# A change to a kernel

A Trainium2 kernel in Tile for eight cores. Each change is traced through the code before it is run; then its result is given, and at the end why.

## The inputs

From the reference program:

~~~python
kernel_name = 'mk_conv_preact_d1_conv_nchw256_e681e6'
_drawn_inputs = setup_float32
def setup_float32(seed: int = 0):
    np.random.seed(seed)
    _w = jnp.asarray
    def _rec_inputs():
        import jax
        import jax.numpy as jnp
        _gk = jax.random.key(0)
        x = 1.508e-05 + 1 * jax.random.normal(jax.random.fold_in(_gk, 1), (4, 256, 256, 256), jnp.float32)
        return x
    x = _rec_inputs()
    def _L0_conv_setup():
        import jax, jax.numpy as jnp
        import numpy as np
        N = 4
        C = 256
        H = 256
        W = 256
        P = 32
        W_GRAD = 0.5
        W_ACT = 0.5
        PROP = 0.5
        def _grad_mag(x):
            n, c, h, w = x.shape
            xf = x.reshape(n * c, 1, h, w)
            gx = jnp.array([[[[-1.0, 0.0, 1.0]]]], dtype=x.dtype)
            gy = jnp.array([[[[-1.0], [0.0], [1.0]]]], dtype=x.dtype)
            dn = ('NCHW', 'OIHW', 'NCHW')
            ex = jax.lax.conv_general_dilated(xf, gx, (1, 1), ((0, 0), (1, 1)), dimension_numbers=dn)
            ey = jax.lax.conv_general_dilated(xf, gy, (1, 1), ((1, 1), (0, 0)), dimension_numbers=dn)
            return (jnp.abs(ex) + jnp.abs(ey)).reshape(n, c, h, w)
        key = jax.random.key(0)
        x = jax.random.normal(key, (N, C, H, W), dtype=jnp.float32)
        return {'x': x}
    _L0_conv_all = _L0_conv_setup()
    _L0_conv_in = {k: v for k, v in _L0_conv_all.items() if k in ()}
    del _L0_conv_all
    return {
        "x": x,
    }
def setup_float32(seed=0):
    import zlib
    import numpy as np
    out = dict(_drawn_inputs(seed))
    spreads = {}
    factors = {}
    for name, (base, spread) in spreads.items():
        noise = np.random.default_rng([zlib.crc32(name.encode()), seed]).standard_normal(out[name].shape)
        drawn = base * np.exp(spread * noise) if base else spread * noise
        out[name] = jnp.asarray(drawn.astype(out[name].dtype))
    for name, factor in factors.items():
        out[name] = (out[name] * factor).astype(out[name].dtype)
    return out
def setup_inputs():
    return {k: jnp.asarray(v).astype(jnp.bfloat16) for k, v in setup_float32(0).items()}
~~~

## The kernel

This version passes the check below.

~~~python
from contextlib import ExitStack
import numpy as np
from concourse import mybir, bass
from concourse.libnrt import get_dma_mask_from_physical, PhysicalAddress, logical_to_physical_core_id
BF = mybir.dt.bfloat16
F32 = mybir.dt.float32
OP = mybir.AluOpType
AF = mybir.ActivationFunctionType
AX = mybir.AxisListType
ET = mybir.EngineType
N, C, H, W = 4, 256, 256, 256
NCORE = 8
SLOTS = 4
NB = 5
STEPS = 16 * N
NWARM = 12
NEL = 8 * H * W
TINY = -1e-37
def input_shard_spec():
    return {}
def _consts():
    p = np.arange(128)
    c, hs = p // 16, p % 16
    h2, c2, pr2 = p // 64, (p // 8) % 8, p % 8
    cols = {}
    m64 = np.arange(64)
    pair = ((c[:, None] == m64 // 8) & ((hs // 2)[:, None] == m64 % 8)).astype(np.float32)
    cols["pair"] = pair
    cols["pos"] = 0.5 * pair
    cols["neg"] = -0.5 * pair
    cols["sht"] = ((p[:, None] == p[None, :] - 1) & (hs[None, :] != 0)).astype(np.float32)
    cols["shb"] = ((p[:, None] == p[None, :] + 1) & (hs[None, :] != 15)).astype(np.float32)
    nb1 = sum(v.shape[1] for v in cols.values())
    for h in range(2):
        cols[f"exp{h}"] = (
            (h2[:, None] == h) & (c2[:, None] == c[None, :]) & (pr2[:, None] == (hs // 2)[None, :])
        ).astype(np.float32)
    cols["idx"] = np.broadcast_to(np.arange(256, dtype=np.float32), (128, 256)).copy()
    nb = sum(v.shape[1] for v in cols.values())
    cols["edge"] = np.stack([hs == 0, hs == 15], 1).astype(np.float32)
    cols["dsel"] = ((h2 * 8 + c2)[:, None] == np.arange(16)[None, :]).astype(np.float32)
    cols["prsel"] = (pr2[:, None] == np.arange(8)[None, :]).astype(np.float32)
    cols["rep8"] = ((p[:, None] < 8) & (p[:, None] == pr2[None, :])).astype(np.float32)
    eye = np.eye(128, dtype=np.float32)
    cols["i25"], cols["ihp"], cols["ihn"] = -2.5 * eye, 0.5 * eye, -0.5 * eye
    k8 = np.arange(8)
    cols["cvec"] = np.broadcast_to(1024.0 + 32.0 * ((k8 == 0) | (k8 == 7)), (128, 8)).astype(np.float32)
    off, o = {}, 0
    for k, v in cols.items():
        off[k] = (o, o + v.shape[1])
        o += v.shape[1]
    arr = np.concatenate(list(cols.values()), 1).astype(np.float32)
    cab = np.zeros((8, 128, 2), np.float32)
    for r in range(8):
        for q in range(2):
            cab[r, :, q] = 32 * r + 16 * q + 8 * h2 + c2
    return arr, off, nb1, nb, cab
def kernel(tc, ins, outs):
    nc = tc.nc
    x, out = ins["x"], outs[0]
    groups = [list(range(8))]
    arr, off, nb1, nb, cab = _consts()
    bfa = arr[:, :nb].astype(mybir.dt.np(BF))
    cbt = nc.inline_tensor(np.ascontiguousarray(bfa[:, :nb1]), name="cbt")
    cbt2 = nc.inline_tensor(np.ascontiguousarray(bfa[:, nb1:]), name="cbt2")
    cft = nc.inline_tensor(np.ascontiguousarray(arr[:, nb:]), name="cft")
    cabt = nc.inline_tensor(cab, name="cabt")
    pid = nc.sync.partition_id()
    with ExitStack() as es:
        P = lambda name, bufs: es.enter_context(tc.sbuf_pool(name=name, bufs=bufs))
        PS = lambda name, bufs: es.enter_context(tc.psum_pool(name=name, bufs=bufs))
        cp = P("cp", 1)
        mp = P("mp", 2)
        gp_ = P("gp", 1)
        sp = P("sp", 2)
        kp = P("kp", 2)
        psA, psX, psM = PS("psA", 2), PS("psX", 4), PS("psM", 2)
        es.enter_context(tc.manual_schedule())
        X = [[cp.tile([128, 16, W], BF, name=f"x{b}{s}") for s in range(SLOTS)] for b in range(2)]
        recv = [cp.tile([128, 7, 4 * W], BF, name=f"recv{b}") for b in range(NB)]
        every = [cp.tile([8, NCORE, 256], F32, name=f"every{b}") for b in range(2)]
        cc = es.enter_context(tc.collective(
            replica_groups=groups, sems=2 * NB + N + 3 + 1 + 2 * SLOTS,
            shared_outs=[t[:] for t in recv + every + X[0] + X[1]]))
        slots = list(cc.sems)
        take = lambda k: [slots.pop(0) for _ in range(k)]
        data, cred, exs, sent, csent, fed = take(NB), take(NB), take(N), take(3), take(1)[0], take(2 * SLOTS)
        def load(n, s):
            xt = X[n % 2][s]
            nc.sync.dma_start(
                out=xt[:].rearrange("p r w -> p (r w)"),
                in_=x[n, bass.ds(pid * 32 + 8 * s, 8)].rearrange("c (hs r) w -> (c hs) (r w)", r=16),
                cond=None if n < 2 else (pid != 0),
            )
            return xt
        junk = cp.tile([128, 16 * W], BF, name="junk")
        nc.gpsimd.memset(junk[:, 0:512], 1.0)
        inv = cp.tile([128, 128], F32, name="inv")
        nc.gpsimd.memset(inv[:], 1.0 / NEL)
        warm = cp.tile([128, 1], F32, name="warm")
        nc.scalar.activation(warm[:], inv[:, 0:1], AF.Sqrt)
        cb = cp.tile([128, nb1], BF, name="cb")
        nc.scalar.dma_start(out=cb[:], in_=cbt[:, :])
        xts = {0: [load(0, s) for s in range(4)]}
        cf = cp.tile([128, arr.shape[1] - nb], F32, name="cf")
        nc.sync.dma_start(out=cf[:], in_=cft[:, :])
        xts[1] = [load(1, s) for s in range(2)]
        cb2 = cp.tile([128, nb - nb1], BF, name="cb2")
        nc.sync.dma_start(out=cb2[:], in_=cbt2[:, :])
        cabs = cp.tile([128, 2], F32, name="cabs")
        nc.sync.dma_start(out=cabs[:], in_=cabt[bass.ds(pid, 1), :, :].rearrange("a p q -> (a p) q"))
        xts[1] += [load(1, s) for s in range(2, 4)]
        B = lambda k: cb[:, off[k][0]:off[k][1]] if off[k][1] <= nb1 else cb2[:, off[k][0] - nb1:off[k][1] - nb1]
        Fc = lambda k: cf[:, off[k][0] - nb:off[k][1] - nb]
        wps = psX.tile([128, 2, W], F32, name="X")
        for i in range(NWARM):
            nc.tensor.matmul(wps[0:64], junk[:, 0:64], junk[:, 0:512], start=True, stop=True)
        tie = cp.tile([128, 2, 256], BF, name="tie")
        sums = []
        for q in range(2):
            t = cp.tile([128, 4], F32, name=f"sums{q}")
            nc.gpsimd.memset(t[:], 0.0)
            sums.append(t)
        def mmseq(seq):
            for o, wk, r, st, sp_ in seq:
                nc.tensor.matmul(o, B(wk), r, start=st, stop=sp_, skip_group_check=True)
        def zipped(a, b):
            r = []
            for i in range(max(len(a), len(b))):
                r += a[i:i + 1] + b[i:i + 1]
            mmseq(r)
        def scores(n):
            st = {"sv": []}
            mine = kp.tile([8, 2, 128], F32, name="mine")
            pr = []
            for q in range(2):
                pr.append(dict(
                    acc=psA.tile([128, 2, W], F32, name="acc"), xs=[None, None],
                    xsb=kp.tile([128, 2, W], F32, name="xsb"), sums=sums[q]))
            half = lambda s: (64 * (s % 2), 64 * (s % 2) + 64)
            def sq(s):
                nc.scalar.activation(junk[:], xts[n][s][:].rearrange("p r w -> p (r w)"), AF.Square,
                                     accum_out=pr[s // 2]["sums"][:, 2 + s % 2:3 + s % 2])
            def xc(s):
                lo, hi = half(s)
                d = pr[s // 2]
                nc.scalar.activation(d["xsb"][lo:hi], d["xs"][s % 2][lo:hi], AF.Copy, accum_out=d["sums"][lo:hi, s % 2:s % 2 + 1])
            def xs_mm(s):
                lo, hi = half(s)
                t = psX.tile([128, 2, W], F32, name="X")
                pr[s // 2]["xs"][s % 2] = t
                return [(t[lo:hi], "pair", xts[n][s][:, 2 * j:2 * j + 2, :], j == 0, j == 7) for j in range(8)]
            def mx(s):
                xt = xts[n][s]
                t = mp.tile([128, 16, W], BF, name="m")
                nc.vector.tensor_tensor(t[:, :, 0:254], xt[:, :, 0:254], xt[:, :, 2:256], OP.max)
                lo, hi = half(s)
                A = pr[s // 2]["acc"][lo:hi]
                return [(A[:, :, 1:255], "pair", t[:, 2 * j:2 * j + 2, 0:254], j == 0, False) for j in range(8)]
            def my(s):
                xt = xts[n][s]
                t = mp.tile([128, 16, W], BF, name="m")
                nc.vector.tensor_tensor(t[:, 1:15, :], xt[:, 0:14, :], xt[:, 2:16, :], OP.max)
                lo, hi = half(s)
                A = pr[s // 2]["acc"][lo:hi]
                return [(A, "pair", t[:, 1 + 2 * j:3 + 2 * j, :], False, False) for j in range(7)]
            def stats_mm(q):
                d = pr[q]
                stp = psM.tile([128, 512], F32, name="psm")
                nc.tensor.matmul(stp[:, 0:4], inv[:], d["sums"][:], start=True, stop=True)
                d["stp"] = stp
            def stats(q):
                d = pr[q]
                mv = kp.tile([128, 4], F32, name="mv")
                nc.vector.tensor_copy(mv[:], d["stp"][:, 0:4])
                em = kp.tile([128, 2, 2], F32, name="em")
                nc.vector.tensor_tensor(em[:], mv[:, 0:2].unsqueeze(2).broadcast_to([128, 2, 2]),
                                        Fc("edge").unsqueeze(1).broadcast_to([128, 2, 2]), OP.mult)
                nv = kp.tile([128, 2], F32, name="nv")
                nc.vector.tensor_tensor(nv[:], mv[:, 0:2], mv[:, 0:2], OP.mult)
                nc.vector.tensor_tensor(nv[:], mv[:, 2:4], nv[:], OP.subtract)
                nc.vector.tensor_scalar(nv[:], nv[:], 0.0, 1e-5, OP.max, OP.add)
                d["mv"], d["em"], d["nv"] = mv, em, nv
            def shift(s):
                shp = psM.tile([128, 512], F32, name="psm")
                xt = xts[n][s]
                nc.tensor.matmul(shp[:, 0:256], B("sht"), xt[:, 15, :], start=True, stop=True)
                nc.tensor.matmul(shp[:, 256:512], B("shb"), xt[:, 0, :], start=True, stop=True)
                return shp
            def halo(s, shp):
                d = pr[s // 2]
                hal = sp.tile([128, 2, W], BF, name="hal")
                for e in range(2):
                    nc.scalar.activation(hal[:, e, :], shp[:, 256 * e:256 * e + 256], AF.Identity,
                                         bias=d["em"][:, s % 2, e:e + 1])
                return hal
            def sqrt(q):
                d = pr[q]
                sd = kp.tile([128, 2], F32, name="sd")
                nc.scalar.activation(sd[:], d["nv"][:], AF.Sqrt)
                d["sd"] = sd
            def ed(s, hal):
                xt = xts[n][s]
                t = sp.tile([128, 2, W], BF, name="ed")
                nc.vector.tensor_tensor(t[:], hal[:], xt[:, 1:15:13, :], OP.max)
                lo, hi = half(s)
                A = pr[s // 2]["acc"][lo:hi]
                return [(A, "pair", t[:], False, False), (A, "pos", xt[:, 0:16:15, :], False, False),
                        (A, "neg", hal[:], False, False)]
            def mm(s):
                xt = xts[n][s]
                t = mp.tile([128, 16, W], BF, name="m")
                nc.vector.tensor_scalar(t[:], xt[:], pr[s // 2]["mv"][:, s % 2:s % 2 + 1], None, OP.max)
                lo, hi = half(s)
                A = pr[s // 2]["acc"][lo:hi]
                return ([(A, "pair", t[:, 2 * j:2 * j + 2, :], False, False) for j in range(8)]
                        + [(A[:, :, 0:256:255], "pair", t[:, 2 * j:2 * j + 2, 1:255:253], False, j == 7) for j in range(8)])
            def patch_sums(q):
                A, xsb = pr[q]["acc"], pr[q]["xsb"]
                blk = lambda t: t[:].rearrange("p a (k w) -> p a k w", k=8)
                for o, wk, r in (
                    (A[:], "i25", xsb[:]),
                    (blk(A)[:, :, :, 0:32:31], "ihp", blk(xsb)[:, :, :, 0:32:31]),
                    (A[:, :, 32:225:32], "ihn", xsb[:, :, 31:224:32]),
                    (A[:, :, 31:224:32], "ihn", xsb[:, :, 32:225:32]),
                ):
                    nc.tensor.matmul(o, Fc(wk), r, start=False, stop=False, skip_group_check=True)
            def pretail(q):
                d = pr[q]
                mv = d["mv"]
                sv = kp.tile([128, 2, 4], F32, name=f"sv{q}")
                m16 = sp.tile([128, 2], BF, name="m16")
                nc.vector.tensor_copy(m16[:], mv[:, 0:2])
                nc.vector.reciprocal(sv[:, :, 0], d["sd"][:])
                nc.vector.scalar_tensor_tensor(sv[:, :, 1], mv[:, 0:2], -1.0, sv[:, :, 0], OP.mult, OP.mult)
                nc.vector.scalar_tensor_tensor(sv[:, :, 2], m16[:], -1.0, sv[:, :, 0], OP.mult, OP.mult)
                nc.vector.tensor_scalar(sv[:, :, 3], sv[:, :, 0], 2.0, None, OP.mult)
                st["sv"].append(sv)
                mP = kp.tile([128, 2], F32, name="mP")
                for h in range(2):
                    nc.vector.tensor_copy(mP[64 * h:64 * h + 64, :], sv[64 * h:64 * h + 64, h, 2:4])
                t1 = kp.tile([128, 8], F32, name="t1")
                nc.vector.tensor_scalar(t1[:], Fc("cvec"), mP[:, 0:1], None, OP.mult)
                d["t1"], d["mP"] = t1, mP
            def tail(q):
                d = pr[q]
                r1 = sp.tile([128, 8], F32, name="r1")
                nc.vector.tensor_reduce(r1[:], d["acc"][:].rearrange("p a (k w) -> p k a w", k=8), AX.XY, OP.add)
                S = kp.tile([128, 8], F32, name=f"S{q}")
                nc.vector.scalar_tensor_tensor(S[:], r1[:], d["mP"][:, 1:2], d["t1"][:], OP.mult, OP.add)
                st[f"S{q}"] = S
                rd = sp.tile([128, 16, 8], F32, name="rd")
                nc.vector.tensor_tensor(
                    rd[:], S[:].unsqueeze(1).broadcast_to([128, 16, 8]),
                    Fc("dsel").unsqueeze(2).broadcast_to([128, 16, 8]), OP.mult)
                gp = psM.tile([128, 512], F32, name="psm")
                nc.tensor.matmul(gp[0:8, 0:128], Fc("prsel"), rd[:].rearrange("p a b -> p (a b)"), start=True, stop=True)
                nc.scalar.copy(mine[:, q, :], gp[0:8, 0:128])
            sq(0)
            mmseq(xs_mm(0))
            xc(0)
            mmseq(mx(0))
            g = my(0)
            sq(1)
            zipped(xs_mm(1), g)
            xc(1)
            g = mx(1)
            sq(2)
            zipped(xs_mm(2), g)
            mmseq(my(1))
            stats_mm(0)
            sh0, sh1 = shift(0), shift(1)
            g = mx(2)
            stats(0)
            hal0, hal1 = halo(0, sh0), halo(1, sh1)
            sqrt(0)
            xc(2)
            sq(3)
            zipped(xs_mm(3), g)
            xc(3)
            mmseq(my(2))
            patch_sums(0)
            g = ed(0, hal0)
            mmseq(g + mm(0))
            g = ed(1, hal1)
            mmseq(g + mm(1))
            pretail(0)
            stats_mm(1)
            sh2, sh3 = shift(2), shift(3)
            mmseq(mx(3))
            stats(1)
            hal2, hal3 = halo(2, sh2), halo(3, sh3)
            sqrt(1)
            mmseq(my(3))
            patch_sums(1)
            if n == 0:
                for q in range(2):
                    nc.vector.tensor_scalar(tie[:, q, :], B("idx"), cabs[:, q:q + 1], TINY, OP.is_lt, OP.mult)
            g = ed(2, hal2)
            mmseq(g + mm(2))
            g = ed(3, hal3)
            mmseq(g + mm(3))
            pretail(1)
            tail(0)
            tail(1)
            if n == 0:
                for i in range(NWARM):
                    wp = psX.tile([128, 2, W], F32, name="X") if i == 0 else wp
                    nc.tensor.matmul(wp[0:64], junk[:, 0:64], junk[:, 0:512], start=True, stop=True)
            st["mine"] = mine
            return st
        def exchange(n, st):
            ev = every[n % 2]
            inc = cc.remote_dma_broadcast_einops(
                ev[:], st["mine"][:].rearrange("p a b -> p (a b)"), remote_sem=exs[n], repeat="R p f -> S p R f")
            cc.wait_inc(exs[n], inc, acquire=[ev[:]])
            st["every"] = ev
        def apply(n, st):
            ev = st["every"][:].rearrange("p r (c k) -> p k (r c)", k=8)
            cnt = kp.tile([128, 2, 8], F32, name="cnt")
            jr = sp.tile([128, 256], BF, name="jr")
            mk = kp.tile([128, 2, 8], BF, name="mk")
            def rank(q, k, src):
                nc.vector.scalar_tensor_tensor(jr[:], src, st[f"S{q}"][:, k:k + 1], tie[:, q, :],
                                               OP.subtract, OP.is_gt, accum_out=cnt[:, q, k:k + 1])
            def coef(q):
                sv = st["sv"][q]
                nc.vector.tensor_scalar(mk[:, q, :], cnt[:, q, :], 127.5, None, OP.is_lt)
                ep = psM.tile([128, 512], F32, name="psm")
                ab = kp.tile([128, 2, 2, 8], F32, name=f"ab{q}")
                for h in range(2):
                    nc.tensor.matmul(ep[:, 8 * h:8 * h + 8], B(f"exp{h}"), mk[:, q, :], start=True, stop=True)
                for h in range(2):
                    e = ep[:, 8 * h:8 * h + 8]
                    nc.vector.tensor_scalar(ab[:, h, 0, :], e, sv[:, h, 0:1], 1.0, OP.mult, OP.add)
                    nc.vector.tensor_scalar(ab[:, h, 1, :], e, sv[:, h, 1:2], None, OP.mult)
                return ab
            def affine(s, ab, ks, act):
                xt, h = xts[n][s], s % 2
                for k in ks:
                    v = xt[:, :, 32 * k:32 * k + 32]
                    if act:
                        nc.scalar.activation(v, v, AF.Identity, scale=ab[:, h, 0, k:k + 1], bias=ab[:, h, 1, k:k + 1])
                    else:
                        nc.vector.tensor_scalar(v, v, ab[:, h, 0, k:k + 1], ab[:, h, 1, k:k + 1], OP.mult, OP.add)
            Rt = []
            for k2 in range(4):
                R = psX.tile([128, 2, W], F32, name="X")
                nc.tensor.matmul(R[:], Fc("rep8")[0:8, :], ev[:, 2 * k2:2 * k2 + 2, :], start=True, stop=True)
                Rt.append(R)
            for q in range(2):
                for k in range(8):
                    rank(q, k, Rt[k // 2][:, k % 2, :])
                ab = coef(q)
                for s, cut in ((2 * q, 6), (2 * q + 1, 3)):
                    affine(s, ab, range(cut), False)
                    affine(s, ab, range(cut, 8), True)
        def own_store(n, s):
            nc.sync.dma_start(
                out=out[n, 8 * s:8 * s + 8].rearrange("c (hs r) w -> (c hs) (r w)", r=16),
                in_=xts[n][s][:].rearrange("p r w -> p (r w)"), cond=(pid == 0))
        def target(arm, base, to):
            tp = logical_to_physical_core_id(base + to)
            pa = PhysicalAddress.from_phys(tp)
            return dict(pid=pa.pnc, routing_id=pa.rid), get_dma_mask_from_physical(int(arm), tp)
        bits = lambda m: [i for i in range(16) if m >> i & 1]
        piece = lambda k: xts[k // 16][k // 4 % 4][:, 4 * (k % 4):4 * (k % 4) + 4, :]
        def step(k, feed=None):
            b = k % NB
            for arm in tc.SwitchCoreId([ET.Pool], n=128):
                r = arm.logical % 8
                base = arm.logical - r
                if r == 0:
                    if k >= NB:
                        rel = [recv[b][:]] + ([X[feed[0] % 2][feed[1]][:]] if feed else [])
                        for t in range(1, 8):
                            to, mask = target(arm, base, t)
                            cc.remote_sem_update(cred[b], **to, dma_engine_mask=1 << bits(mask)[t % len(bits(mask))],
                                                 release=rel, local_sem=csent)
                    else:
                        cc.wait_entry_barrier(synchronizes=[])
                    tot = sum(len(bits(get_dma_mask_from_physical(logical_to_physical_core_id(base + t), int(arm))))
                              for t in range(1, 8))
                    cc.wait_inc(data[b], tot, acquire=[recv[b][:]])
                    if feed:
                        mask = get_dma_mask_from_physical(logical_to_physical_core_id(base + 1), int(arm))
                        cc.wait_inc(fed[4 * (feed[0] % 2) + feed[1]], len(bits(mask)), acquire=[X[feed[0] % 2][feed[1]][:]])
                else:
                    to, mask = target(arm, base, 0)
                    if k >= 3:
                        cc.wait_inc(sent[k % 3], len(bits(mask)), block_collective=True)
                        nc.gpsimd.keepalive_nop([nc.gpsimd.lower_ap(piece(k - 3))])
                    if k >= NB:
                        cc.wait_inc(cred[b], 1, block_collective=True)
                    cc.remote_dma(recv[b][:, r - 1, :], piece(k).rearrange("p r w -> p (r w)"), remote_sem=data[b],
                                  local_sem=sent[k % 3], dma_engine_mask=mask, **to)
                    if feed and r == 1:
                        cc.remote_dma(X[feed[0] % 2][feed[1]][:].rearrange("p r w -> p (r w)"), feed[2][:],
                                      remote_sem=fed[4 * (feed[0] % 2) + feed[1]], dma_engine_mask=mask, **to)
            n, s, qt = k // 16, k // 4 % 4, k % 4
            ov = out[n].rearrange("(r s c) (hs f rr) w -> r s f (c hs) (rr w)", r=8, s=4, hs=16, f=4)
            nc.sync.dma_start(
                out=ov[1:8, s, qt].rearrange("r p e -> p r e"), in_=recv[b][:], cond=(pid == 0))
        def stage(n, s):
            stg = gp_.tile([128, 16 * W], BF, name="stg")
            nc.sync.dma_start(out=stg[:], in_=x[n, 8 * s:8 * s + 8].rearrange("c (hs r) w -> (c hs) (r w)", r=16),
                              cond=(pid == 1))
            return (n, s, stg)
        sts = {0: scores(0)}
        exchange(0, sts[0])
        apply(0, sts[0])
        sts[1] = scores(1)
        for s in range(SLOTS):
            own_store(0, s)
        staged = stage(2, 0)
        for k in range(STEPS):
            n, s, qt = k // 16, k // 4 % 4, k % 4
            if n and qt == 0:
                own_store(n, s)
            j = (k - 8) // 4
            feed = None
            if k >= 8 and qt == 0 and j < 8:
                feed = staged
            step(k, feed)
            if feed:
                staged = stage(2 + (j + 1) // 4, (j + 1) % 4) if j < 7 else None
                if j % 4 == 3:
                    sts[2 + j // 4] = scores(2 + j // 4)
            i = (k - 6) // 4
            if k >= 6 and qt == 2 and i < 8:
                xts.setdefault(2 + i // 4, []).append(load(2 + i // 4, i % 4))
            if k % 16 == 10 and n + 1 < N:
                exchange(n + 1, sts[n + 1])
                apply(n + 1, sts[n + 1])
        for arm in tc.SwitchCoreId([ET.Pool], n=128):
            r = arm.logical % 8
            base = arm.logical - r
            if r == 0:
                cc.wait_inc(csent, 7 * (STEPS - NB), block_collective=True)
            else:
                mask = target(arm, base, 0)[1]
                for k in range(STEPS - 3, STEPS):
                    cc.wait_inc(sent[k % 3], len(bits(mask)), block_collective=True)
~~~

## The check

Each version is built for the chip and then run in the instruction-level simulator with its race detector on. The run must end, and the outputs must be finite and agree with the reference within bounds. A version can fail by a data race, a semaphore race, a deadlock, NaN or inf, wrong values, a read of memory that it has not written, or a refusal by the build. The simulator fills memory that was never written with NaN and refuses most reads of bytes that still belong to an earlier tile. Tile gives a tile its slot at its first write; tiles of one tag take their slots in the order in which the code first writes them, while other ready work may be reordered; a deadlock over slots is found when the kernel is built. The race detector takes semaphore waits and drains, with what follows from them, as order. Queue order serves between TensorE's matmuls and transposes, except in the row-tile case below; on another engine it does not order a compute instruction's write after an earlier compute instruction's read, whatever the distance. It also counts as data races, when nothing orders them, two engines on one PSUM bank and 32-partition quadrant, reads included; two matmuls from different row tiles of one tiling mode into one bank and quadrant; and two Pool instructions in which different Q7 cores both read or both write the same 16 partitions, the cores being counted from each operand's start partition. A wait on an engine's compute instruction covers its earlier compute instructions. Most reads of SBUF or PSUM bytes last written under another tensor's name are refused, padding included.

## Change 1, to the kernel above

~~~diff
--- before.py
+++ after.py
@@ -42,7 +42,7 @@
     cols["prsel"] = (pr2[:, None] == np.arange(8)[None, :]).astype(np.float32)
     cols["rep8"] = ((p[:, None] < 8) & (p[:, None] == pr2[None, :])).astype(np.float32)
     eye = np.eye(128, dtype=np.float32)
-    cols["i25"], cols["ihp"], cols["ihn"] = -2.5 * eye, 0.5 * eye, -0.5 * eye
+    cols["ihp"], cols["ihn"] = 0.5 * eye, -0.5 * eye
     k8 = np.arange(8)
     cols["cvec"] = np.broadcast_to(1024.0 + 32.0 * ((k8 == 0) | (k8 == 7)), (128, 8)).astype(np.float32)
     off, o = {}, 0
@@ -70,7 +70,7 @@
         P = lambda name, bufs: es.enter_context(tc.sbuf_pool(name=name, bufs=bufs))
         PS = lambda name, bufs: es.enter_context(tc.psum_pool(name=name, bufs=bufs))
         cp = P("cp", 1)
-        mp = P("mp", 2)
+        mp = P("mp", 3)
         gp_ = P("gp", 1)
         sp = P("sp", 2)
         kp = P("kp", 2)
@@ -79,12 +79,6 @@
         X = [[cp.tile([128, 16, W], BF, name=f"x{b}{s}") for s in range(SLOTS)] for b in range(2)]
         recv = [cp.tile([128, 7, 4 * W], BF, name=f"recv{b}") for b in range(NB)]
         every = [cp.tile([8, NCORE, 256], F32, name=f"every{b}") for b in range(2)]
-        cc = es.enter_context(tc.collective(
-            replica_groups=groups, sems=2 * NB + N + 3 + 1 + 2 * SLOTS,
-            shared_outs=[t[:] for t in recv + every + X[0] + X[1]]))
-        slots = list(cc.sems)
-        take = lambda k: [slots.pop(0) for _ in range(k)]
-        data, cred, exs, sent, csent, fed = take(NB), take(NB), take(N), take(3), take(1)[0], take(2 * SLOTS)
         def load(n, s):
             xt = X[n % 2][s]
             nc.sync.dma_start(
@@ -93,14 +87,14 @@
                 cond=None if n < 2 else (pid != 0),
             )
             return xt
+        cb = cp.tile([128, nb1], BF, name="cb")
+        nc.scalar.dma_start(out=cb[:], in_=cbt[:, :])
         junk = cp.tile([128, 16 * W], BF, name="junk")
         nc.gpsimd.memset(junk[:, 0:512], 1.0)
         inv = cp.tile([128, 128], F32, name="inv")
         nc.gpsimd.memset(inv[:], 1.0 / NEL)
         warm = cp.tile([128, 1], F32, name="warm")
         nc.scalar.activation(warm[:], inv[:, 0:1], AF.Sqrt)
-        cb = cp.tile([128, nb1], BF, name="cb")
-        nc.scalar.dma_start(out=cb[:], in_=cbt[:, :])
         xts = {0: [load(0, s) for s in range(4)]}
         cf = cp.tile([128, arr.shape[1] - nb], F32, name="cf")
         nc.sync.dma_start(out=cf[:], in_=cft[:, :])
@@ -121,6 +115,12 @@
             t = cp.tile([128, 4], F32, name=f"sums{q}")
             nc.gpsimd.memset(t[:], 0.0)
             sums.append(t)
+        cc = es.enter_context(tc.collective(
+            replica_groups=groups, sems=2 * NB + N + 3 + 1 + 2 * SLOTS,
+            shared_outs=[t[:] for t in recv + every + X[0] + X[1]]))
+        slots = list(cc.sems)
+        take = lambda k: [slots.pop(0) for _ in range(k)]
+        data, cred, exs, sent, csent, fed = take(NB), take(NB), take(N), take(3), take(1)[0], take(2 * SLOTS)
         def mmseq(seq):
             for o, wk, r, st, sp_ in seq:
                 nc.tensor.matmul(o, B(wk), r, start=st, stop=sp_, skip_group_check=True)
@@ -166,7 +166,7 @@
                 return [(A, "pair", t[:, 1 + 2 * j:3 + 2 * j, :], False, False) for j in range(7)]
             def stats_mm(q):
                 d = pr[q]
-                stp = psM.tile([128, 512], F32, name="psm")
+                stp = psX.tile([128, 2, W], F32, name="X")[:, 0, :]
                 nc.tensor.matmul(stp[:, 0:4], inv[:], d["sums"][:], start=True, stop=True)
                 d["stp"] = stp
             def stats(q):
@@ -219,7 +219,6 @@
                 A, xsb = pr[q]["acc"], pr[q]["xsb"]
                 blk = lambda t: t[:].rearrange("p a (k w) -> p a k w", k=8)
                 for o, wk, r in (
-                    (A[:], "i25", xsb[:]),
                     (blk(A)[:, :, :, 0:32:31], "ihp", blk(xsb)[:, :, :, 0:32:31]),
                     (A[:, :, 32:225:32], "ihn", xsb[:, :, 31:224:32]),
                     (A[:, :, 31:224:32], "ihn", xsb[:, :, 32:225:32]),
@@ -241,6 +240,10 @@
                     nc.vector.tensor_copy(mP[64 * h:64 * h + 64, :], sv[64 * h:64 * h + 64, h, 2:4])
                 t1 = kp.tile([128, 8], F32, name="t1")
                 nc.vector.tensor_scalar(t1[:], Fc("cvec"), mP[:, 0:1], None, OP.mult)
+                r2 = kp.tile([128, 8], F32, name="r2")
+                nc.vector.tensor_reduce(r2[:], d["xsb"][:].rearrange("p a (k w) -> p k a w", k=8), AX.XY, OP.add)
+                nc.vector.tensor_scalar(r2[:], r2[:], mP[:, 1:2], -2.5, OP.mult, OP.mult)
+                nc.vector.tensor_tensor(t1[:], t1[:], r2[:], OP.add)
                 d["t1"], d["mP"] = t1, mP
             def tail(q):
                 d = pr[q]
@@ -249,7 +252,7 @@
                 S = kp.tile([128, 8], F32, name=f"S{q}")
                 nc.vector.scalar_tensor_tensor(S[:], r1[:], d["mP"][:, 1:2], d["t1"][:], OP.mult, OP.add)
                 st[f"S{q}"] = S
-                rd = sp.tile([128, 16, 8], F32, name="rd")
+                rd = gp_.tile([128, 16, 8], F32, name="rd")
                 nc.vector.tensor_tensor(
                     rd[:], S[:].unsqueeze(1).broadcast_to([128, 16, 8]),
                     Fc("dsel").unsqueeze(2).broadcast_to([128, 16, 8]), OP.mult)
@@ -284,7 +287,6 @@
             mmseq(g + mm(0))
             g = ed(1, hal1)
             mmseq(g + mm(1))
-            pretail(0)
             stats_mm(1)
             sh2, sh3 = shift(2), shift(3)
             mmseq(mx(3))
@@ -293,6 +295,7 @@
             sqrt(1)
             mmseq(my(3))
             patch_sums(1)
+            pretail(0)
             if n == 0:
                 for q in range(2):
                     nc.vector.tensor_scalar(tie[:, q, :], B("idx"), cabs[:, q:q + 1], TINY, OP.is_lt, OP.mult)
@@ -318,7 +321,7 @@
         def apply(n, st):
             ev = st["every"][:].rearrange("p r (c k) -> p k (r c)", k=8)
             cnt = kp.tile([128, 2, 8], F32, name="cnt")
-            jr = sp.tile([128, 256], BF, name="jr")
+            jr = gp_.tile([128, 256], BF, name="jr")
             mk = kp.tile([128, 2, 8], BF, name="mk")
             def rank(q, k, src):
                 nc.vector.scalar_tensor_tensor(jr[:], src, st[f"S{q}"][:, k:k + 1], tie[:, q, :],
@@ -399,6 +402,8 @@
                                       remote_sem=fed[4 * (feed[0] % 2) + feed[1]], dma_engine_mask=mask, **to)
             n, s, qt = k // 16, k // 4 % 4, k % 4
             ov = out[n].rearrange("(r s c) (hs f rr) w -> r s f (c hs) (rr w)", r=8, s=4, hs=16, f=4)
+            if k >= 2:
+                nc.sync.clobber_nop([nc.sync.lower_ap(recv[(k - 2) % NB][:])])
             nc.sync.dma_start(
                 out=ov[1:8, s, qt].rearrange("r p e -> p r e"), in_=recv[b][:], cond=(pid == 0))
         def stage(n, s):
@@ -410,13 +415,15 @@
         exchange(0, sts[0])
         apply(0, sts[0])
         sts[1] = scores(1)
-        for s in range(SLOTS):
+        for s in range(2):
             own_store(0, s)
         staged = stage(2, 0)
         for k in range(STEPS):
             n, s, qt = k // 16, k // 4 % 4, k % 4
             if n and qt == 0:
                 own_store(n, s)
+            if k in (3, 6):
+                own_store(0, 1 + k // 3)
             j = (k - 8) // 4
             feed = None
             if k >= 8 and qt == 0 and j < 8:
~~~

### Trace

1. Hunks in order.
 - `_consts`: `i25` leaves `cft`, 128 fp32 columns fewer.
 - `mp` goes from 2 to 3 slots of tag `m`.
 - `tc.collective` moves below the loads, memsets and `sums`.
 - The `cb` load goes ahead of `junk`.
 - `stp` moves from `psM`/`psm` to `psX`/`X`.
 - The `i25` matmul leaves `patch_sums`; `pretail` gains `r2`.
 - `rd` and `jr` move from `sp` (2) to `gp_` (1).
 - `pretail(0)` moves below `patch_sums(1)`.
 - A `clobber_nop` on `recv[(k - 2) % NB]` enters the sync queue.
 - `own_store(0,2)` and `own_store(0,3)` move to k=3 and k=6.

2. Space, in bytes per partition, each tile padded to 32.
 - `cp`: X 8×8192 = 65536; recv 5×14336 = 71680; every 2×8192 = 16384; junk 8192; inv 512; cb 448×2 = 896; cf 2+16+8+128+128+128+8 = 418 columns, 1672, padded 1696; cb2 1024; tie 1024; warm, cabs and two sums 128. Total 167072.
 - `mp`: 3×8192 = 24576, running 191648.
 - `gp_`: stg 8192, rd 512, jr 512, running 200864.
 - `sp`: hal 1024, ed 1024, m16 32, r1 32, twice, 4224, running 205088.
 - `kp`: mine 1024, xsb 2048, mv, em, nv, sd 128, sv0 and sv1 64, mP, t1, r2 96, S0 and S1 64, cnt 64, mk 32, ab0 and ab1 256; 3776 twice, 7552, running 212640.
 The Trainium skill's SBUF page leaves about 208 KiB, 212992, after the descriptor scratch. 352 bytes remain. With `rd` and `jr` double-buffered, or with `i25` kept, the sum would be over. It fits, narrowly.

3. Does dropping `i25` leave its term out? Before, A gained -2.5·xsb, `r1` summed A over each 2×32 block, and `S = r1*mP[:,1:2] + t1`. Now `r2` sums xsb with the same `"p a (k w) -> p k a w"` view, and `nc.vector.tensor_scalar(r2[:], r2[:], mP[:, 1:2], -2.5, OP.mult, OP.mult)` then `t1 + r2` give the same term in fp32. `mP` is filled on both 64-partition halves just above. `xsb` rows 0-63 come from `xc(0)` and 64-127 from `xc(1)`, both issued earlier; for q=1 from `xc(2)` and `xc(3)`. All operands are SBUF fp32 starting at partition 0, so the Vector quadrant rule is not touched.

4. Does acc rely on the removed matmul to start some columns? `mx(s)` with j==0 has start=True on columns 1:255 of its half, clearing the bits of that bank in two quadrants. `my(s)` then writes all 256 columns without start, so columns 0 and 255 are overwritten first. The PSUM page states clear bits mean overwrite. `patch_sums` follows `my(1)` or `my(3)`, so its remaining strided matmuls only add. Nothing depended on `i25`.

5. `stp` in tag `X`, four slots. First trip: wps 0, xs0 1, xs1 2, xs2 3, stp0 takes wps's slot, xs3 takes xs0's (read by `xc(0)`), stp1 takes xs1's (read by `xc(1)`), wp takes stp0's (read by `stats(0)`, ahead of `xc(2)`). R0 to R3 take those of xs2, xs3, stp1 and wp. Is any needed reader issued behind its waiter on the tensor queue? Readers are on Scalar and Vector: `xc(2)` stands before `xs_mm(3)`, `stats(0)`'s copy of stp0 needs only the stp0 matmul, and wp waits only on earlier code. In a later trip without wp the order is xs0, xs1, xs2, stp0, xs3, stp1, R0..R3; each predecessor's readers (ranks, xc, stats copies) are likewise issued earlier. No cycle. Banks: psA 2, psX 4, psM 2, eight in all. `[:, 0, :]` is [128, 256]; columns 0:4 are written and only they are read.

6. Tag `psm` is left with sh0, sh1, sh2, sh3, gp0, gp1, then the `ep` tiles. sh2 waits for `halo(0)` and sh3 for `halo(1)`, both already issued and dependent on stp0, which precedes sh2 on the tensor queue. The chain runs one way.

7. Does delaying `pretail(0)` past `stats(1)` and `sqrt(1)` lose data? It needs mv0 and sd0; mv1 and sd1 take second slots in `kp`. mP, t1 and r2 each have two tiles alive until `tail(0)` and `tail(1)`, two slots. `st["sv"].append` still runs q=0 then q=1, so `st["sv"][q]` stays right. With bufs 2, the next scores pass reuses slots whose readers are all earlier. `tail(0)` comes after `pretail(0)`. The `tie` computation shares nothing with it.

8. `rd` with one slot: `tail(1)` writes it after the `prsel` matmul of `tail(0)`, issued earlier and waited for by Tile. `jr` is never read; one slot costs only waits. `mp` with three slots relaxes waits only.

9. Moved collective. `cc` is first used in `exchange(0, ...)`, and `data, cred, exs, sent, csent, fed` are taken before that; `load` does not use them. `recv`, `every` and `X` exist at the new place. Could a peer now write a shared tensor too early? The entry announcement can only come later, after X loads have been issued. `every` and `recv` have no earlier access. X is written remotely only from step 8, after `cc.wait_inc(cred[b], 1, ...)`, whose sender releases `X[feed[0] % 2][feed[1]]`. The announcement's own lowering is not printed; no printed line makes the later place worse. Being still the last context entered, it also exits first as before.

10. Moved stores. k=3 gives `1 + 3 // 3` = 2, k=6 gives `1 + 6 // 3` = 3, so each of slots 0..3 is stored once. X[0][2] is next written by `load(2,2)` at k=14 (other cores) and by the feed at k=16; X[0][3] at k=18 and k=20. Both stores are traced earlier, so the load waits and `rel` at k=16 and k=20 covers the reads. `apply(0)` finished its in-place affine earlier in the code, and the store depends on it.

11. The nop. k=2 clobbers recv[0], read by the store of step 0; k=7 recv[0], read by step 5; k=63 recv[1], read by step 61. Does it destroy data not yet stored? The store of step k-2 is earlier, and the nop, tracked as a write after that read, waits for its completion. The store of step k reads recv[k % 5], two slots away.

12. Does the nop race with remote data? recv[(k-2) % 5] is next filled for step k+3. For k=2 that is step 5, where the root sends `cred[0]` with `release=rel` containing `recv[0]`; the nop at k=2 is an earlier access of it, so the credit follows. Senders wait on `cred[b]`. First fills, b=0..4, are acquired at steps 0..4, before the nops of steps 2..6 through the stores. On non-root cores no remote write reaches recv. The last nops, k=61..63, precede no refill.

13. Can the nop hang? The sync queue waits at k for the store of k-2, already issued on it, which needs Pool's `data` wait of k-2. Pool at k+3 waits for the nop of k. Core 1's `stage` also sits behind nops on its own skipped stores, which depend on earlier steps only. Every edge points to a smaller step or to something earlier in the same step, so it unwinds.

14. The early `cb` load has no predecessor and all readers follow it.

15. Forecast: a pass is expected. The riskiest new access is the `clobber_nop` write of `recv[(k - 2) % NB]`; it is closed by `rel = [recv[b][:]] + ...` in the credit three steps later. The remaining doubts are the 352 bytes of space and the unseen lowering of the moved collective.

Verdict before the run: it passes the check (chance of passing: 82 in 100).

### Result

The version passed the check.

## Why change 1 passed

A near version was refused by the build:

~~~text
ValueError: Not enough space for pool "kp" with 7.375 kb per partition, max_allocated=0 in MemoryType.SB. There was 6.5625 kb per partition left
Pool allocated at kernel.py:70
~~~

From that version to this one:

~~~diff
--- before.py
+++ after.py
@@ -253,5 +253,5 @@
                 nc.vector.scalar_tensor_tensor(S[:], r1[:], d["mP"][:, 1:2], d["t1"][:], OP.mult, OP.add)
                 st[f"S{q}"] = S
-                rd = sp.tile([128, 16, 8], F32, name="rd")
+                rd = gp_.tile([128, 16, 8], F32, name="rd")
                 nc.vector.tensor_tensor(
                     rd[:], S[:].unsqueeze(1).broadcast_to([128, 16, 8]),
@@ -322,5 +322,5 @@
             ev = st["every"][:].rearrange("p r (c k) -> p k (r c)", k=8)
             cnt = kp.tile([128, 2, 8], F32, name="cnt")
-            jr = sp.tile([128, 256], BF, name="jr")
+            jr = gp_.tile([128, 256], BF, name="jr")
             mk = kp.tile([128, 2, 8], BF, name="mk")
             def rank(q, k, src):
~~~

The tightest place is SBUF space. `mp = P("mp", 3)` adds one 8192-byte `m` slot, and `r2` adds 64 bytes to `kp`; dropping `i25` returns 512 bytes. What makes it fit is `rd = gp_.tile(...)` and `jr = gp_.tile(...)`: each is 512 bytes per partition, so one slot instead of two saves 1024 bytes.

The near version differs only in keeping both in `sp`. Its message gives 7.375 kb needed for `kp`, 7552 bytes, against 6.5625 kb left, 6720 bytes: 832 short. The 1024 bytes saved leave 7744, so `kp` fits with 192 bytes over. The rule, that every pool must fit in what the earlier ones leave, comes from the message; the SBUF page gives only about 208 KiB.

One slot is safe for the data: the next `rd` write follows the `prsel` matmul that read the last one, and `jr` is never read.

The removed term survives in `nc.vector.tensor_scalar(r2[:], r2[:], mP[:, 1:2], -2.5, OP.mult, OP.mult)`. The nop on `recv[(k - 2) % NB]` precedes the credit for that buffer, three steps later, through `release=rel`. These passed in the simulator; a chip run is not run.

The trace in hindsight. The cause was reached in step 2, which decided it: its 7552 bytes for `kp` equal the message's 7.375 kb, and it saw that double-buffered `rd` and `jr` would not fit.

Step 2 is false in "352 bytes remain", repeated in step 15: the message's 6720 bytes plus 1024 minus 7552 give 192. The sum used 212992 as the limit; the message implies 160 bytes less.

Step 7 is false in counting `r2` among the tiles alive until `tail(0)` and `tail(1)`: its last reader is the add into `t1` in `pretail`, and `tail` reads only `mP` and `t1`. The verdict is not touched.

Step 13 is false in "needs Pool's `data` wait of k-2": that `wait_inc` has no `block_collective=True`, so it executes nothing, and the store itself waits for the count.

Step 9 rested on the unprinted lowering of the collective. The pass settles that doubt for the simulator, and the space doubt for the build.

To carry over. When a change adds a slot to a pool of large tiles, add up every pool in bytes and check what pays for it; here two 512-byte scratch tags cut from two slots to one decided whether the last pool fitted.
